# A change to a kernel

A Trainium2 kernel in raw Bass. Each change is traced through the code before it is run; then its result is given, and at the end why.

## The inputs

The reference program's inputs, by name, type and shape:

~~~text
x: float32 [2, 2048, 512]
ctx_768: float32 [2, 128, 384]
g_xattn: float32 [2]
g_ffn: float32 [2]
L0_xattn_Wq: float32 [512, 512]
L0_xattn_bq: float32 [512]
L0_xattn_Wkv: float32 [1024, 384]
L0_xattn_bkv: float32 [1024]
L0_xattn_Wo: float32 [512, 512]
L0_xattn_bo: float32 [512]
L0_ffn_w_router: float32 [512]
L0_ffn_W_qkv: float32 [1536, 512]
L0_ffn_W_out: float32 [512, 512]
L0_ffn_g1: float32 [512]
L0_ffn_g2: float32 [512]
L0_ffn_W1: float32 [1365, 512]
L0_ffn_W2: float32 [1365, 512]
L0_ffn_W3: float32 [512, 1365]
L1_xattn_Wq: float32 [512, 1024]
L1_xattn_Wk: float32 [384, 1024]
L1_xattn_Wv: float32 [384, 1024]
L1_xattn_Wo: float32 [1024, 512]
L1_xattn_bo: float32 [512]
L1_ffn_w1: float32 [2048, 512]
L1_ffn_conv_w: float32 [2048, 1, 3]
L1_ffn_conv_b: float32 [2048]
L1_ffn_w2: float32 [512, 2048]
~~~

## The kernel

This version passes the check below. Parts that the changes do not touch are left out, as marked.

~~~python
from contextlib import ExitStack, contextmanager
import numpy as np
import concourse.bass as bass
from concourse import mybir
ALU = mybir.AluOpType
ACT = mybir.ActivationFunctionType
AX = mybir.AxisListType
F32 = mybir.dt.float32
F32R = mybir.dt.float32r
BF16 = mybir.dt.bfloat16
I8 = mybir.dt.int8
I32 = mybir.dt.int32
P = 128
NB = 2
S = 2048
D = 512
KD = D // P
# ... lines 18 to 21 left out
TILE = 512
# ... lines 23 to 48 left out
def need(eng, sem, value):
    if not (isinstance(value, int) and value <= 0):
# ... lines 51 to 67 left out
def is_last(lap, par, n):
    return isinstance(lap, int) and 2 * lap + par >= STEPS - n
def tile_view(x):
    return x.rearrange("(b n c p) d -> b n p c d", b=NB, c=SUB, p=P)
def constants(nc, ctx, io):
# ... lines 73 to 81 left out
    made, loaded = ctx.enter_context(nc.semaphore("const_made")), ctx.enter_context(nc.semaphore("gates_loaded"))
# ... lines 83 to 110 left out
def context_tensors(nc, ctx, L):
    sb = lambda n, s, d: ctx.enter_context(nc.sbuf_tensor(L["name"] + n, s, d))
    kh, kl = (sb(n, [P, L["inner"] // P, NB, CTX], F32R) for n in ("k_high", "k_low"))
    return kh, kl, sb("V", [P, NB, L["inner"]], F32)
class ContextStage:
    def __init__(self, nc, ctx, sem, io, L, kept_tensors, ps):
        sb = lambda n, s: ctx.enter_context(nc.sbuf_tensor(L["name"] + n, s, F32))
        inner, MT = L["inner"], L["inner"] // P
        self.io, self.L, self.ps = io, L, ps
        self.kh, self.kl, self.V = kept_tensors
        self.cT, self.wk, self.wv = sb("ctxT", [P, KC, NB * CTX]), sb("wk", [P, KC, inner]), sb("wv", [P, KC, inner])
        self.kT = sb("kT", [P, MT, NB, CTX])
        if L["bias"]:
            self.bk, self.bv = sb("bk", [P, MT]), sb("bv", [P, inner])
        self.loaded, self.made, self.kept_k, self.kept_v, self.high, self.low = (
            sem("kv_" + n) for n in ("loaded", "made", "kept_k", "kept_v", "high", "low"))
        self.MT, self.NV = MT, NB * (inner // TILE)
        self.n_loads = 5 if L["bias"] else 3
    def load(self, sp):
        rows = lambda x: x.rearrange("(k p) n -> p k n", p=P)
        io, L = self.io, self.L
        sp.dma_start(self.cT[:, :, :], rows(io["ctxT"])).then_inc(self.loaded, 16)
        sp.dma_start(self.wk[:, :, :], rows(io[L["wk"]])).then_inc(self.loaded, 16)
        sp.dma_start(self.wv[:, :, :], rows(io[L["wv"]])).then_inc(self.loaded, 16)
        if L["bias"]:
            sp.dma_start(self.bk[:, :], io["bk0"]).then_inc(self.loaded, 16)
            sp.dma_start(self.bv[:, :], io["bv0"].rearrange("(a n) -> a n", a=1).to_broadcast([P, L["inner"]]))\
              .then_inc(self.loaded, 16)
    def multiply(self, pe):
        pe.wait_ge(self.loaded, 16 * self.n_loads)
        for n in range(self.MT + self.NV):
            if n >= 4:
                need(pe, self.kept_k, min(n - 3, self.MT))
                need(pe, self.kept_v, n - 3 - self.MT)
            for k in range(KC):
                if n < self.MT:
                    mm = pe.matmul(self.ps[:, n % 4, 0:NB * CTX], self.wk[:, k, n * P:(n + 1) * P],
                                   self.cT[:, k, :], start=k == 0, stop=k == KC - 1)
                else:
                    b, h = divmod(n - self.MT, self.NV // NB)
                    mm = pe.matmul(self.ps[:, n % 4, :], self.cT[:, k, b * CTX:(b + 1) * CTX],
                                   self.wv[:, k, h * TILE:(h + 1) * TILE], start=k == 0, stop=k == KC - 1)
            mm.then_inc(self.made, 1)
    def keep_k(self, act, tiles=None):
        for n in range(self.MT) if tiles is None else tiles:
            act.wait_ge(self.made, n + 1)
            src = self.ps[:, n % 4, 0:NB * CTX].rearrange("p (b c) -> p b c", b=NB)
            if self.L["bias"]:
                act.activation(self.kT[:, n, :, :], src, ACT.Identity, bias=self.bk[:, n:n + 1]).then_inc(self.kept_k, 1)
            else:
                act.activation(self.kT[:, n, :, :], src, ACT.Copy).then_inc(self.kept_k, 1)
    def high_k(self, act):
        act.wait_ge(self.kept_k, self.MT)
        act.activation(self.kh[:, :, :, :], self.kT[:, :, :, :], ACT.Copy).then_inc(self.high, 1)
    def keep_v_biased(self, dve):
        for n in range(self.NV):
            b, h = divmod(n, self.NV // NB)
            dve.wait_ge(self.made, self.MT + n + 1)
            cols = slice(h * TILE, (h + 1) * TILE)
            dve.tensor_tensor(self.V[:, b, cols], self.ps[:, (self.MT + n) % 4, :], self.bv[:, cols], ALU.add)\
               .then_inc(self.kept_v, 1)
    def keep_v(self, act, parts=None):
        for n in range(self.NV) if parts is None else parts:
            b, h = divmod(n, self.NV // NB)
            act.wait_ge(self.made, self.MT + n + 1)
            act.activation(self.V[:, b, h * TILE:(h + 1) * TILE], self.ps[:, (self.MT + n) % 4, :], ACT.Copy)\
               .then_inc(self.kept_v, 1)
    def low_k(self, pool):
        pool.wait_ge(self.high, 1)
        pool.tensor_tensor(self.kl[:, :, :, :], self.kT[:, :, :, :], self.kh[:, :, :, :].bitcast(F32), ALU.subtract)\
            .then_inc(self.low, 1)
def attention(nc, io, cst, L, context=None):
    dh, inner = L["dh"], L["inner"]
    QT = inner // P
    QG = QT // GROUPS
    HT = P // dh
    name = L["name"]
    scale = float(dh) ** -0.5
    tg = cst["gates"][:, L["gate"]:L["gate"] + 1]
    with stage_semaphores(nc, name) as sem, ExitStack() as ctx:
        sb = lambda n, s, d=F32: ctx.enter_context(nc.sbuf_tensor(name + n, s, d))
        kh, kl, V = context or context_tensors(nc, ctx, L)
        RING, OT = 2 * QG, QT // QG
        wqh, wql = sb("wq_high", [P, KD, inner], F32R), sb("wq_low", [P, KD, inner], F32R)
        woh, wol = sb("wo_high", [P, QT, D], F32R), sb("wo_low", [P, QT, D], F32R)
        bq, bo = sb("bq", [P, QT]), sb("bo", [P, D])
        X = sb("x", [P, SUB, D])
        R = [sb(f"res{i}", [P, SUB, D]) for i in range(2)]
        xt = [sb(f"xT{i}", [P, KD, P]) for i in range(2)]
        xh, xl = sb("xT_high", [P, KD, TILE], F32R), sb("xT_low", [P, KD, TILE], F32R)
        qh, ql = sb("q_high", [P, RING, TILE], F32R), sb("q_low", [P, RING, TILE], F32R)
        with ExitStack() as raw:
            sr = lambda n, s: raw.enter_context(nc.sbuf_tensor(name + n, s, F32))
            wq, wo = sr("wq_raw", [P, KD, inner]), sr("wo_raw", [P, QT, D])
        oT = sb("oT", [P, 2, 2, OT, TILE], F32R)
        oh, ol = [oT[:, i, 0, :, :] for i in range(2)], [oT[:, i, 1, :, :] for i in range(2)]
        of = sb("o", [P, TILE]) if QG == 1 else None
        pr = sb("probs", [P, HG, TILE])
        rz = sb("rz", [P, TILE])
        stats, mv = sb("stats", [P, SUB, BN]), sb("mv", [P, SUB, 2])
        var, rstd = sb("var", [P, SUB]), sb("rstd", [P, SUB])
        mx = sb("mx", [P, SUB, HG])
        m2 = sb("m2", [P, SUB, P], BF16)
        mT = sb("mT", [P, TILE], BF16)
        post = L["post"]
        if post == "route":
            wr = sb("w_router", [P, D])
            N2 = [sb(f"xn2_{i}", [P, SUB, D]) for i in range(2)]
            rt = [sb(f"router{i}", [P, SUB]) for i in range(2)]
            junk = sb("junk", [P, D])
            tgf = cst["gates"][:, 2:3]
        else:
            N2 = [sb(f"xq_{i}", [P, SUB, D], BF16) for i in range(2)]
            N8, xn = sb("xq8", [P, D], I8), sb("xn2", [P, D])
            am = sb("amax", [P, SUB])
            ra = sb("ramax", [P, SUB])
            rt = [sb(f"rs{i}", [P, SUB]) for i in range(2)]
            zb, zf = N2[1][0:1, 0, :], rt[1][0:1, 0:1]
            zeroed, edges = sem("zeroed"), sem("edges")
        st2, mv2 = sb("stats2", [P, SUB, BN]), sb("mv2", [P, SUB, 2])
        var2, rstd2 = sb("var2", [P, SUB]), sb("rstd2", [P, SUB])
        SC = ctx.enter_context(nc.psum_tensor(name + "SC", [P, HG, TILE], F32))
        PJ = ctx.enter_context(nc.psum_tensor(name + "PJ", [P, TILE], F32))
        stage = None if context else ContextStage(nc, ctx, sem, io, L, (kh, kl, V), SC)
        TX = ctx.enter_context(nc.psum_tensor(name + "TX", [P, KD, P], F32))
        OB = ctx.enter_context(nc.psum_tensor(name + "OB", [P, TILE], F32))
        ZB = ctx.enter_context(nc.psum_tensor(name + "ZB", [P, TILE], F32))
        first_banks = (PJ, OB, ZB)
        last_banks = (ZB[:, :], PJ[:, :])
        TXF = TX[:, :, :].rearrange("p k n -> p (k n)")
        mps = SC[:, HG - 1, 0:TILE // 2].bitcast(BF16)
        w_in, b_in = sem("w_in"), sem("b_in")
        sp_passed, dve_passed = sem("sp_passed"), sem("dve_passed")
        x_in, r_in = sem("x_in"), [sem(f"r_in{i}") for i in range(2)]
        wq_hi, wq_lo = sem("wq_high"), sem("wq_low")
        stored = [sem(f"stored{i}") for i in range(2)]
        wo_sc, wo_hi, wo_lo, bo_ok, m2z = (sem(n) for n in ("wo_scaled", "wo_high", "wo_low", "bo_scaled", "m2_zeroed"))
        ln_st, ln_mv, ln_var, ln_rs, ln_x = (sem(n) for n in ("ln_stats", "ln_mv", "ln_var", "ln_rstd", "ln_x"))
        x_tr, x_te, x_hi, x_lo = sem("x_transposed"), sem("xT_kept"), sem("xT_high"), sem("xT_low")
        q_mm, q_hi, q_ev = sem("q_made"), sem("q_high"), sem("q_ready")
        m_mm, m_mx, m_hi, m_lo, m_tr, m_te = (sem(n) for n in (
            "m_scores", "m_max", "m_hi", "m_lo", "m_transposed", "mT_ready"))
        s_mm, s_ex = sem("s_made"), sem("probs_ready")
        z_mm, pv, z_r = sem("z_made"), sem("pv_made"), sem("rz_ready")
        o_ok, o_hi, o_lo = sem("o_divided"), sem("oT_high"), sem("oT_low")
        z_ln, z_ex, z_t = sem("z_ln"), sem("rz_guess"), sem("z_times_guess")
        w_mm, fin, biased = sem("out_made"), sem("x_added"), sem("res_biased")
        p_st, p_mv, p_var, p_rs, p_xn, p_done = (sem(n) for n in (
            "post_stats", "post_mv", "post_var", "post_rstd", "post_xn", "post_done"))
        p_am, p_ra, p_i8, p_bf = (sem(n) for n in ("post_amax", "post_ramax", "post_int8", "post_bf16"))
        x_dr, out_dr = tile_view(io[L["x"]]), tile_view(io[L["out"]])
        def heads_of(t):
            return [(t * HT + r, slice(r * dh, (r + 1) * dh)) for r in range(HT)]
        slot = [g % HT * QG + g // HT for g in range(HG)]
        by_slot = lambda m: m.rearrange("p c (r t x) -> p c t r x", r=HT, t=QG)
        by_head = lambda m: m.rearrange("p c (t r) -> p c t r", t=QG)
        PV = P // HG
        UNITS = SUB * QG
        def q_ahead(lap, par, j):
            return (2 * lap + par, lap, par, j + 2) if j < 2 else (2 * lap + par + 1, lap + par, par ^ 1, j - 2)
        def has_q_ahead(lap, par, j):
            return j < 2 or not is_last(lap, par, 1)
        def out_units(lap, par, j):
            if QG == 1:
                return [(-1, 0, j, PJ[:, :] if j == 1 else TXF)]
            back, half = (-1, 1) if j < 2 else (0, 0)
            return [(back, half, 2 * (j % 2) + i, (ZB, PJ)[i][:, :]) for i in range(2)]
        def unit(n, half, c):
            return UNITS * n + SUB * half + c
        block = ctx.enter_context(nc.Block())
        @block.sync
        def _(sp):
            rows = lambda x: x.rearrange("(k p) n -> p k n", p=P)
            def load_x(lap, par):
                sp.dma_start(X[:, :, :], x_dr[par, lap]).then_inc(x_in, 16)
            load_x(0, 0)
            sp.dma_start(wq[:, :, :], rows(io[L["wq"]])).then_inc(w_in, 16)
            if L["bias"]:
                sp.dma_start(bq[:, :], io["bq0"]).then_inc(w_in, 16)
            if stage:
                stage.load(sp)
            sp.wait_ge(x_tr, SUB)
            load_x(0, 1)
            sp.dma_start(wo[:, :, :], rows(io[L["wo"]])).then_inc(b_in, 16)
            sp.dma_start(bo[:, :], io[L["bo"]].rearrange("(a n) -> a n", a=1).to_broadcast([P, D])).then_inc(b_in, 16)
            if post == "route":
                sp.dma_start(wr[:, :], io["w_router"].rearrange("(a n) -> a n", a=1).to_broadcast([P, D]))\
                  .then_inc(b_in, 16)
            if post == "quantise":
                sp.wait_ge(zeroed, 2)
                for b in range(NB):
                    for t in (0, S + 1):
                        sp.dma_start(io["xq_d"][b, t:t + 1, :], zb).then_inc(edges, 16)
                        sp.dma_start(io["rs_d"][b:b + 1, t:t + 1], zf).then_inc(edges, 16)
                sp.wait_ge(edges, 16 * 4 * NB)
            for par in range(2):
                sp.sem_inc(stored[par], 48)
            def store(lap, par):
                n = 2 * lap + par
                wait_apart(sp, p_done, SUB * (n + 1), sp_passed)
                sp.dma_start(out_dr[par, lap], R[par][:, :, :]).then_inc(stored[par], 16)
                if post == "route":
                    sp.dma_start(tile_view(io["xn2_d"])[par, lap], N2[par][:, :, :]).then_inc(stored[par], 16)
                    sp.dma_start(io["scores_d"].rearrange("(b n c p) -> b n p c", b=NB, c=SUB, p=P)[par, lap],
                                 rt[par][:, :], allow_slow_non_contiguous=True).then_inc(stored[par], 16)
                else:
                    sp.dma_start(padded_tile_view(io["xq_d"])[par, lap], N2[par][:, :, :]).then_inc(stored[par], 16)
                    sp.dma_start(io["rs_d"][:, 1:S + 1].rearrange("b (n c p) -> b n p c", c=SUB, p=P)[par, lap],
                                 rt[par][:, :], allow_slow_non_contiguous=True).then_inc(stored[par], 16)
            def step(lap, par):
                n = 2 * lap + par
                wait_apart(sp, stored[par], 48 * (lap + 1), sp_passed)
                sp.dma_start(R[par][:, :, :], x_dr[par, lap]).then_inc(r_in[par], 16)
                if not is_last(lap, par, 2):
                    wait_apart(sp, x_tr, SUB * (n + 2), sp_passed)
                    load_x(lap + 1, par)
                if not (isinstance(lap, int) and n == 0):
                    store(lap - 1 + par, par ^ 1)
            run_steps(sp, step, 2)
            store(LAPS - 1, 1)
            for par in range(2):
                sp.wait_ge(stored[par], 48 * (LAPS + 1))
        @block.gpsimd
        def _(pool):
            pool.memset(m2[:, :, :], 0.0).then_inc(m2z, 1)
            if post == "quantise":
                pool.memset(zb, 0.0).then_inc(zeroed, 1)
                pool.memset(zf, 0.0).then_inc(zeroed, 1)
            def ln_rstd(n):
                pool.wait_ge(ln_var, n + 1)
                pool.tensor_tensor(rstd[:, :], var[:, :], cst["minus_half"][:, :], ALU.pow).then_inc(ln_rs, 1)
            def low_x(n, c):
                pool.wait_ge(x_hi, SUB * n + c + 1)
                pool.tensor_tensor(xl[:, :, c * P:(c + 1) * P], xt[c % 2][:, :, :], xh[:, :, c * P:(c + 1) * P].bitcast(F32),
                                   ALU.subtract).then_inc(x_lo, 1)
            def low_o(n, par, j):
                pool.wait_ge(o_hi, QT * n + j + 1)
                pool.tensor_tensor(ol[par][:, j, :], of[:, :], oh[par][:, j, :].bitcast(F32), ALU.subtract)\
                    .then_inc(o_lo, 1)
            def post_rstd(n, c):
                pool.wait_ge(p_var, SUB * n + c + 1)
                pool.tensor_tensor(rstd2[:, c:c + 1], var2[:, c:c + 1], cst["minus_half"][:, 0:1], ALU.pow)\
                    .then_inc(p_rs, 1)
            def add_bias(lap, par, chunks):
                pool.wait_ge(r_in[par], 16 * (lap + 1))
                for c in chunks:
                    pool.tensor_tensor(R[par][:, c, :], R[par][:, c, :], bo[:, :], ALU.add).then_inc(biased, 1)
            ln_rstd(0)
            for c in range(SUB):
                low_x(0, c)
            if stage:
                stage.low_k(pool)
# ... lines 363 to 372 stand in the diff
                for j in range(GROUPS):
                    turn_x = j == 1 and not last
                    if turn_x:
                        low_x(n + 1, 0)
                    if turn_x and QG == 1:
                        low_x(n + 1, 1)
                    if QG == 1:
# ... lines 380 to 385 stand in the diff
                        add_bias(lap, par, (2, 3))
                    if turn_x:
                        low_x(n + 1, 2)
                        low_x(n + 1, 3)
                    if j == GROUPS - 1 and not is_last(lap, par, 2):
                        ln_rstd(n + 2)
                    if not first:
                        for back, half, c, bank in out_units(lap, par, j):
                            if half == QG - 1:
                                post_rstd(n + back, c)
            run_steps(pool, step, 2, front=2)
            for c in range(SUB):
                post_rstd(STEPS - 1, c)
        @block.scalar
        def _(act):
            def keep_xT(n, c):
                act.wait_ge(x_tr, SUB * n + c + 1)
                need(act, x_lo, SUB * n + c - 1)
                act.activation(xt[c % 2][:, :, :], TX[:, :, :], ACT.Copy).then_inc(x_te, 1)
                act.wait_ge(x_te, SUB * n + c + 1)
                if c == 0:
                    need(act, q_mm, QT * n)
                act.activation(xh[:, :, c * P:(c + 1) * P], xt[c % 2][:, :, :], ACT.Copy).then_inc(x_hi, 1)
            def keep_mT(k):
                act.wait_ge(m_tr, k + 1)
                act.activation(mT[:, :], mps, ACT.Copy).then_inc(m_te, 1)
            def keep_q(n, m, bank=PJ):
                act.wait_ge(q_mm, QT * n + m + 1)
                if L["bias"]:
                    act.activation(qh[:, m % RING, :], bank[:, :], ACT.Identity, bias=bq[:, m:m + 1]).then_inc(q_hi, 1)
                else:
                    act.activation(qh[:, m % RING, :], bank[:, :], ACT.Copy).then_inc(q_hi, 1)
            def guess_rz(n, j):
                k = GROUPS * n + j + 1
                need(act, o_ok, QT * n + QG * j)
                act.wait_ge(z_mm, k)
# ... lines 422 to 427 stand in the diff
                act.activation(oh[i][:, m, :], of[:, :] if QG == 1 else OB[:, :], ACT.Copy).then_inc(o_hi, 1)
            act.preload_act_table_set("natural_log_exp_and_others")
            for c in range(SUB):
                keep_xT(0, c)
            act.wait_ge(w_in, 32 if L["bias"] else 16)
            for k in range(KD):
                act.activation(wqh[:, k, :], wq[:, k, :], ACT.Copy).then_inc(wq_hi, 1)
            for m in range(RING):
                keep_q(0, m, first_banks[m % 3])
# ... lines 437 to 455 stand in the diff
                    qn, _, _, qj = q_ahead(lap, par, j)
                    more_q = has_q_ahead(lap, par, j)
                    turn_x = j == 1 and not last
                    if more_q:
                        keep_q(qn, QG * qj)
# ... lines 461 to 466 stand in the diff
                        keep_xT(n + 1, 2 - QG)
                    if turn_x and QG > 1:
                        high_o(n, par, j, 0)
                        keep_xT(n + 1, 1)
                    if turn_x and QG == 1:
                        high_o(n, par, j, 0)
                        keep_xT(n + 1, 2)
                    if not turn_x:
                        high_o(n, par, j, 0)
                    if j < GROUPS - 1 or not last:
                        keep_mT(GROUPS * n + j + 1)
                    if turn_x and QG > 1:
                        keep_xT(n + 1, 2)
                    if turn_x:
                        keep_xT(n + 1, 3)
                    if QG > 1:
                        high_o(n, par, j, 1)
            run_steps(act, step, 2, front=2)
        @block.tensor
        def _(pe):
            ident = cst["ident"]
            def transpose_x(n, c):
                pe.wait_ge(ln_x, SUB * n + c + 1)
                need(pe, x_te, SUB * n + c)
                if c == 0 and QG == 1:
                    need(pe, fin, unit(n - 2, 0, 1))
                for k in range(KD):
                    mm = pe.transpose(TX[:, k, :], X[:, c, k * P:(k + 1) * P], ident[:, :])
                mm.then_inc(x_tr, 1)
            def project_q(n, m, bank=PJ, banks=1):
                pe.wait_ge(x_hi, SUB * (n + 1))
                pe.wait_ge(x_lo, SUB * (n + 1))
                need(pe, q_ev, QT * n + m + 1 - banks)
                for k in range(KD):
                    for w, x in ((wqh, xh), (wql, xh), (wqh, xl)):
                        mm = pe.matmul(bank[:, :], w[:, k, m * P:(m + 1) * P], x[:, k, :],
                                       start=k == 0 and x is xh and w is wqh, stop=k == KD - 1 and x is xl)
                mm.then_inc(q_mm, 1)
            def project_out(i, k0, c, bank, part, parts):
                for k in range(part * OT // parts, (part + 1) * OT // parts):
                    for o, w in ((oh, woh), (oh, wol), (ol, woh)):
                        mm = pe.matmul(bank, o[i][:, k, c * P:(c + 1) * P], w[:, k0 + k, :],
                                       start=k == 0 and o is oh and w is woh, stop=k == OT - 1 and o is ol)
                if part == parts - 1:
                    mm.then_inc(w_mm, 1)
            def scores_for_max(n, par, j):
                pe.wait_ge(q_ev, QT * n + QG * (j + 1))
                for t in range(QG):
                    i = QG * j + t
                    for c in range(SUB):
                        toks = slice(c * P, (c + 1) * P)
                        for g, f in heads_of(t):
                            mm = pe.matmul(SC[:, g, toks], qh[f, i % RING, toks], kh[f, i, par, :], start=True, stop=True)
                mm.then_inc(m_mm, 1)
            def turn_maxima(k):
                pe.wait_ge(m_lo, k + 1)
                for c in range(SUB):
                    mm = pe.transpose(mps[:, c * P:(c + 1) * P], m2[:, c, :], cst["identb"][:, :])
                mm.then_inc(m_tr, 1)
            def weigh(n, par, j, t):
                if t:
                    pe.wait_ge(o_lo, QT * n + QG * j + t)
                elif QG > 1:
                    need(pe, o_lo, QT * n + QG * j)
                for g in range(HG):
                    v = (HG * j + g) * dh + t * PV
                    mm = pe.matmul(OB[g * PV:(g + 1) * PV, :], V[:, par, v:v + PV], pr[:, g, :],
                                   start=True, stop=True)
                mm.then_inc(pv, 1)
            for c in range(SUB):
                transpose_x(0, c)
            pe.wait_ge(wq_hi, KD)
            pe.wait_ge(wq_lo, KD)
            for m in range(RING):
                project_q(0, m, first_banks[m % 3], 3)
            if stage:
                stage.multiply(pe)
                pe.wait_ge(stage.kept_v, stage.NV)
                pe.wait_ge(stage.low, 1)
            scores_for_max(0, 0, 0)
            turn_maxima(0)
            def step(lap, par):
                n = 2 * lap + par
                first = isinstance(lap, int) and n == 0
                last = is_last(lap, par, 1)
                for j in range(GROUPS):
# ... lines 553 to 564 left out
                    units = [] if first and j < 2 or first and QG == 1 else out_units(lap, par, j)
# ... lines 566 to 592 left out
                    if more and (QG > 1 or first):
                        turn_maxima(GROUPS * n + j + 1)
                    for u, (back, half, c, bank) in enumerate(units):
                        if first and j == 2 and u == 0 or not first and j == 0 and u == 0:
                            pe.wait_ge(wo_lo, QT)
                        i, k0 = (par ^ 1, 0) if QG == 1 else (half, OT * half)
                        pe.wait_ge(o_lo, QT * (n + back) + OT * (half + 1))
# ... lines 600 to 630 left out
            for c in range(SUB):
                u = unit(STEPS - 1, QG - 1, c)
                pe.wait_ge(fin, u if c == 0 else max(u - 1, unit(STEPS - 1, QG - 1, 0)))
                project_out(1, OT * (QG - 1), c, last_banks[c % 2], 0, 1)
        @block.vector
        def _(dve):
# ... lines 637 to 645 left out
            def ln_apply(n):
                dve.wait_ge(ln_rs, n + 1)
                for c in range(SUB):
                    dve.tensor_scalar(X[:, c, :], X[:, c, :], mv[:, c, 0:1], rstd[:, c:c + 1],
                                      ALU.subtract, ALU.mult).then_inc(ln_x, 1)
# ... lines 651 to 665 left out
            def route(n, lap, par, c):
# ... lines 667 to 670 left out
                dve.tensor_scalar(N2[par][:, c, :], R[par][:, c, :], mv2[:, c, 0:1], rstd2[:, c:c + 1],
                                  ALU.subtract, ALU.mult).then_inc(p_xn, 1)
# ... lines 673 to 677 left out
            def quantise(n, lap, par, c):
# ... lines 679 to 682 left out
                dve.tensor_scalar(xn[:, :], R[par][:, c, :], mv2[:, c, 0:1], rstd2[:, c:c + 1],
                                  ALU.subtract, ALU.mult).then_inc(p_xn, 1)
# ... lines 685 to 696 left out
            finish = route if post == "route" else quantise
            def keep_q_low(n, m, bank=PJ):
                dve.wait_ge(q_hi, QT * n + m + 1)
                r = m % RING
                if L["bias"]:
                    dve.scalar_tensor_tensor(out=ql[:, r, :], in0=bank[:, :], scalar=bq[:, m:m + 1],
                                             in1=qh[:, r, :].bitcast(F32), op0=ALU.add, op1=ALU.subtract)\
                       .then_inc(q_ev, 1)
                else:
                    dve.tensor_tensor(ql[:, r, :], bank[:, :], qh[:, r, :].bitcast(F32), ALU.subtract)\
# ... lines 707 to 709 left out
            for k in range(KD):
                dve.wait_ge(wq_hi, k + 1)
                dve.tensor_tensor(wql[:, k, :], wq[:, k, :], wqh[:, k, :].bitcast(F32), ALU.subtract).then_inc(wq_lo, 1)
# ... lines 713 to 717 left out
            def maxima(k):
# ... lines 719 to 726 left out
                dve.tensor_tensor(m[:, :, :, :, 1], by_head(mx[:, :, :]), m[:, :, :, :, 0], ALU.subtract).then_inc(m_lo, 1)
# ... lines 728 to 736 left out
            def low_o(n, j, t):
                m = (QG * j + t) % OT
                dve.wait_ge(o_hi, QT * n + QG * j + t + 1)
                dve.tensor_tensor(ol[j // 2][:, m, :], OB[:, :], oh[j // 2][:, m, :].bitcast(F32), ALU.subtract)\
                   .then_inc(o_lo, 1)
            def refine_rz(k):
# ... lines 743 to 745 left out
                dve.scalar_tensor_tensor(out=rz[:, :], in0=ZB[:, :], scalar=2.0, in1=rz[:, :], op0=ALU.subtract,
# ... lines 747 to 749 left out
            def step(lap, par):
                n = 2 * lap + par
                first = isinstance(lap, int) and n == 0
                ahead, last = not is_last(lap, par, 2), is_last(lap, par, 1)
                back1 = (n - 1, lap - 1 + par, par ^ 1)
                for j in range(GROUPS):
# ... lines 756 to 773 left out
                    if QG > 1 and not first and j in (1, 2):
                        for c in (2 * j - 2, 2 * j - 1):
                            finish(*back1, c)
                    for back, half, c, bank in [] if first and (QG == 1 or j < 2) else out_units(lap, par, j):
# ... lines 778 to 780 left out
                    if QG == 1 and not first and j:
# ... lines 782 to 786 left out
                if not first and QG == 1:
# ... lines 788 to 793 left out
LAYER0 = dict(name="A_", dh=32, inner=512, bias=True, gate=0, wk="WkT0", wv="WvT0", wq="WqT0", wo="WoT0", bo="bo0",
              x="x", out="x1_d", post="route")
LAYER1 = dict(name="D_", dh=64, inner=1024, bias=False, gate=1, wk="Wk1", wv="Wv1", wq="Wq1", wo="Wo1", bo="bo1",
              x="x1_d", out="x3_d", post="quantise")
# ... lines 798 to 817 left out
WH = WP // 2
# ... lines 819 to 851 left out
def round_piece(act, wb, i):
    act.wait_ge(wb["loaded"][i % 2], 16 * (WH + i // 2 + 1))
    act.activation(wb["raw"][i % 2][:, :], wb["raw"][i % 2][:, :], ACT.Identity, bias=wb["magic"][:, :],
                   scale=wb["inv"][:, i // WH:i // WH + 1]).then_inc(wb["rounded"], 1)
def cap_piece(dve, wb, i):
    raw = wb["raw"][i % 2][:, :]
    dve.wait_ge(wb["rounded"], i + 1)
    dve.tensor_scalar(raw, raw, ROUND, 1.0, ALU.subtract, ALU.min).then_inc(wb["capped"], 1)
# ... lines 860 to 867 left out
def choose_tokens(nc, io, cst, idx, xs, base, prefetch, context):
    NC = S // P
    ON_ACT = 6
    with stage_semaphores(nc, "B_") as sem, ExitStack() as ctx:
# ... lines 872 to 876 left out
        before, places = sb("before", [P, P]), sb("places", [P, CAP])
# ... lines 878 to 882 left out
        loaded, rows, turned, cols = sem("consts"), sem("rows"), sem("turned"), sem("cols")
# ... lines 884 to 888 left out
        with nc.Block() as block:
            @block.sync
            def _(sp):
                sp.dma_start(s_rc[:, :], io["scores_d"].rearrange("(c p) -> c p", p=P)).then_inc(rows, 16)
                for b in range(NB):
                    sp.dma_start(s_row[:, b, :], io["scores_d"][b * S:(b + 1) * S].rearrange("(a n) -> a n", a=1)
                                 .to_broadcast([P, S])).then_inc(rows, 16)
# ... lines 896 to 901 left out
            def _(pe):
                pe.wait_ge(rows, 16 * (1 + NB))
# ... lines 904 to 957 left out
            def _(act):
                def compare(b):
                    for i, c in enumerate(range(NC - ON_ACT, NC)):
                        n = b * NC + c
                        for side, (cols_, scale, bias, sign) in enumerate((
# ... lines 963 to 965 left out
                            act.activation(ahead[:, cols_], s_row[:, b, cols_], ACT.Relu, bias=bias[:, n:n + 1],
                                           scale=scale).then_inc(relus, 1)
                            act.wait_ge(relus, k + 1)
                            act.activation(marks[:, cols_], ahead[:, cols_], ACT.Sign, scale=sign,
# ... lines 970 to 990 left out
def choice_layer(nc, io, cst, context, mean):
    NS = NB * HALVES
    HD = D // H
    QT = D // P
    scale = float(HD) ** -0.5
    tgf = cst["gates"][:, 2:3]
    with stage_semaphores(nc, "C_") as sem, ExitStack() as ctx:
# ... lines 998 to 1004 left out
        w_in = sem("weights_in")
        def prefetch(sp):
            rows = lambda x: x.rearrange("(k p) n -> p k n", p=P)
            for n, g in enumerate(("g1", "g2")):
                sp.dma_start(gf[:, n, :], io[g].rearrange("(a n) -> a n", a=1).to_broadcast([P, D])).then_inc(w_in, 16)
            sp.dma_start(maskf[:, :, :], io["c_masks"]).then_inc(w_in, 16)
            sp.dma_start(wqkv[:, :, :], rows(io["WqkvT"])).then_inc(w_in, 16)
            sp.dma_start(wout[:, :, :], rows(io["WoutT"])).then_inc(w_in, 16)
            sp.dma_start(w1[:, :, :], rows(io["W1T"])).then_inc(w_in, 16)
            sp.dma_start(w2[:, :, :], rows(io["W2T"])).then_inc(w_in, 16)
# ... lines 1015 to 1047 left out
        with nc.Block() as block:
            @block.vector
            def _(dve):
                dve.wait_ge(w_in, 16 * 7)
                norm_dve(dve, xs, 0, "1", stat, ve, sc, out)
                dve.tensor_copy(mask[:, :, :], maskf[:, :, :]).then_inc(ve, 1)
                for n in range(QT):
                    dve.wait_ge(ev, n + 1)
                    dve.tensor_tensor(ql[:, n, :], PS[:, n, :], qh[:, n, :].bitcast(F32), ALU.subtract)\
                       .then_inc(q_low, 1)
            @block.gpsimd
            def _(pool):
                norm_pool(pool, ve, sc)
                for part in (*kzh, *kzl):
                    pool.memset(part[:, :, :].bitcast(F32), 0.0).then_inc(kz_zero, 1)
            @block.tensor
            def _(pe):
                pe.wait_ge(w_in, 16 * 7)
# ... lines 1066 to 1081 left out
            def _(act):
                for k in range(KD):
                    act.wait_ge(turned, k + 1)
                    act.activation(hT[:, k, :], PS[:, k, :], ACT.Copy).then_inc(kept, 1)
                for n in range(3 * QT):
                    act.wait_ge(made, n + 1)
                    out = qh[:, n, :] if n < QT else kv[:, n - QT, :]
                    act.activation(out, PS[:, n % 8, :], ACT.Copy).then_inc(ev, 1)
# ... lines 1090 to 1100 left out
        rows = lambda g: slice(g * HD, (g + 1) * HD)
        with nc.Block() as block:
# ... lines 1103 to 1109 left out
            def _(pe):
# ... lines 1111 to 1127 left out
                for n, (b, j) in enumerate(units):
# ... lines 1129 to 1151 left out
                    for out, lhs in ((ZB, lambda f, h: cst["ones"][:, 0:HD]), (OB, lambda f, h: V[:, b * HALVES + h, f])):
                        for g in range(HG):
                            f = slice((j * HG + g) * HD, (j * HG + g + 1) * HD)
                            pe.matmul(out[rows(g), :], lhs(f, 0), pr[:, g, 0:CAP], start=True, stop=True)
                            mm = pe.matmul(out[rows(g), P:CAP], lhs(f, 1), pr[:, g, CAP:W], start=False, stop=True,
# ... lines 1157 to 1159 left out
            def _(act):
                def split_k(n):
                    b, j = units[n]
                    for g in range(HG):
                        act.activation(kzh[n % 2][rows(g), g, :], kT[rows(g), j, b * CAP:(b + 1) * CAP], ACT.Copy)\
# ... lines 1165 to 1167 left out
                for n in range(len(units)):
                    act.wait_ge(m_tr, n + 1)
                    act.activation(mT[:, :], mps, ACT.Copy).then_inc(m_te, 1)
                    for g in range(HG):
                        act.wait_ge(s_mm, HG * n + g + 1)
                        need(act, pv, n)
                        act.activation(pr[:, g, :], PS[:, g, 0:W], ACT.Exp, scale=scale).then_inc(s_ex, 1)
# ... lines 1175 to 1179 left out
            def _(pool):
                for n, (b, j) in enumerate(units):
                    if n >= 2:
                        pool.wait_ge(s_mm, HG * (n - 1))
                    for g in range(HG):
                        pool.wait_ge(kz_h, HG * n + g + 1)
                        need(pool, kz_l, HG * n + g)
                        pool.tensor_tensor(kzl[n % 2][rows(g), g, :], kT[rows(g), j, b * CAP:(b + 1) * CAP],
                                           kzh[n % 2][rows(g), g, :].bitcast(F32), ALU.subtract).then_inc(kz_l, 1)
            @block.vector
            def _(dve):
                def maxima(n):
# ... lines 1192 to 1201 left out
                    dve.tensor_tensor(d[:, :, :, 1], mx[:, :, :], d[:, :, :, 0], ALU.subtract).then_inc(m_lo, 1)
# ... lines 1203 to 1216 left out
        with nc.Block() as block:
# ... lines 1218 to 1250 left out
            def _(act):
                for k in range(KD):
                    act.wait_ge(turned, k + 1)
                    act.activation(hT[:, k, :], PS[:, k, :], ACT.Copy).then_inc(kept, 1)
# ... lines 1255 to 1328 left out
def ternary_layer(nc, io, cst, mean):
    tg = cst["gates"][:, 3:4]
    with stage_semaphores(nc, "E_") as sem, ExitStack() as ctx:
# ... lines 1332 to 1519 left out
        def _(act):
            def keep_xT(n, half):
                act.wait_ge(x_tr, 2 * n + half + 1)
                act.activation(XT[n % 2][:, 2 * half:2 * half + 2, :], TX[:, :, :], ACT.Copy).then_inc(x_te, 1)
            def to_bf16(n, c):
# ... lines 1525 to 1527 left out
                act.activation(yb[:, :, toks], y8[:, :, toks], ACT.Copy).then_inc(qb, 1)
            def products(n, p):
# ... lines 1530 to 1532 left out
                act.activation(U[i % 2][:, 1, :], hs[i % NBUF][:, 1, 1:TILE + 1], ACT.Copy,
                               scale=cw[:, 2 * p + 1, 1:2]).then_inc(co, 1)
# ... lines 1535 to 1537 left out
                act.activation(Y[n % 2][:, 2 * p, :], hs[i % NBUF][:, 0, 0:TILE], ACT.Copy,
                               scale=cw[:, 2 * p, 0:1]).then_inc(tl, 1)
                m = 2 * p + 1
                act.activation(Y[n % 2][:, m, :], hs[i % NBUF][:, 1, 0:TILE], ACT.Identity,
                               bias=cb[:, m:m + 1], scale=cw[:, m, 0:1]).then_inc(tl, 1)
            def unit_out(n):
                act.wait_ge(un_ok, n + 1)
                need(act, o_ok, SUB * (n - 1))
                act.activation(f2[n % 2][:, :], un[:, :], ACT.Copy, scale=mg[:, :]).then_inc(f_ok, 1)
# ... lines 1547 to 1553 left out
            act.activation(XH[:, :, :], ht, ACT.Copy).then_inc(xh_ok, 1)
            act.activation(rsh[:, :], hr, ACT.Copy).then_inc(xh_ok, 1)
# ... lines 1556 to 1573 left out
        def _(dve):
            def scale(n, p):
# ... lines 1576 to 1621 left out
            dve.tensor_scalar(mg[:, :], mean[:, 1:2], tg, None, ALU.mult).then_inc(cw_ok, 1)
# ... lines 1623 to 1627 left out
            for n in range(STEPS + 2):
                for p in range(MP):
# ... lines 1630 to 1632 left out
                    if n < STEPS:
                        scale(n, p)
# ... lines 1635 to 1660 left out
    arrays, io = {}, {}
# ... lines 1662 to 1664 left out
        io[name] = nc.dram_tensor(f"in_{name}", a.shape, mybir.dt.from_np(a.dtype), kind="ExternalInput").ap()
# ... lines 1666 to 1668 left out
        io[name] = nc.dram_tensor(name, shape, dt, kind="Internal").ap()
# ... lines 1670 to 1673 left out
~~~

## The check

Each version is built for the chip and then run in the instruction-level simulator with its race detector on. The run must end, and the outputs must be finite and agree with the reference within bounds. A version can fail by a data race, a semaphore race, a deadlock, NaN or inf, wrong values, a read of memory that it has not written, or a refusal by the build. The simulator fills memory that was never written with NaN and refuses most reads of bytes that still belong to an earlier tile.

## Change 1, to the kernel above

~~~diff
--- before.py
+++ after.py
@@ -363,10 +363,11 @@
             ln_rstd(1)
             pool.wait_ge(b_in, 48 if post == "route" else 32)
             pool.tensor_scalar(bo[:, :], bo[:, :], tg, None, ALU.mult).then_inc(bo_ok, 1)
-            for k in range(QT):
-                pool.wait_ge(wo_hi, k + 1)
-                pool.tensor_tensor(wol[:, k, :], wo[:, k, :], woh[:, k, :].bitcast(F32), ALU.subtract).then_inc(wo_lo, 1)
             pool.wait_ge(bo_ok, 1)
+            def low_wo(part):
+                for k in range(part * QT // 2, (part + 1) * QT // 2):
+                    pool.wait_ge(wo_hi, k + 1)
+                    pool.tensor_tensor(wol[:, k, :], wo[:, k, :], woh[:, k, :].bitcast(F32), ALU.subtract).then_inc(wo_lo, 1)
             def step(lap, par):
                 n = 2 * lap + par
                 first, last = isinstance(lap, int) and n == 0, is_last(lap, par, 1)
@@ -380,6 +381,8 @@
                         low_o(n, par, j)
                     if turn_x and QG > 1:
                         low_x(n + 1, 1)
+                    if first and j < 2:
+                        low_wo(j)
                     if j == 0:
                         add_bias(lap, par, (0, 1))
                     if j == QG:
@@ -422,6 +425,13 @@
                 act.activation(rz[:, :], ZB[:, :], ACT.Ln).then_inc(z_ln, 1)
                 act.wait_ge(z_ln, k)
                 act.activation(rz[:, :], rz[:, :], ACT.Exp, scale=-1.0).then_inc(z_ex, 1)
+            def split_wo(part):
+                act.wait_ge(b_in, 48 if post == "route" else 32)
+                for k in range(part * QT // 2, (part + 1) * QT // 2):
+                    act.activation(wo[:, k, :], wo[:, k, :], ACT.Copy, scale=tg).then_inc(wo_sc, 1)
+                for k in range(part * QT // 2, (part + 1) * QT // 2):
+                    act.wait_ge(wo_sc, k + 1)
+                    act.activation(woh[:, k, :], wo[:, k, :], ACT.Copy).then_inc(wo_hi, 1)
             def high_o(n, par, j, t):
                 i, m = par if QG == 1 else j // 2, (QG * j + t) % OT
                 act.wait_ge(o_ok, QT * n + QG * j + t + 1)
@@ -437,19 +447,14 @@
             if stage:
                 stage.keep_k(act)
                 stage.high_k(act)
-            act.wait_ge(b_in, 48 if post == "route" else 32)
-            for k in range(QT):
-                act.activation(wo[:, k, :], wo[:, k, :], ACT.Copy, scale=tg).then_inc(wo_sc, 1)
             keep_mT(0)
-            for k in range(QT):
-                act.wait_ge(wo_sc, k + 1)
-                act.activation(woh[:, k, :], wo[:, k, :], ACT.Copy).then_inc(wo_hi, 1)
             act.wait_ge(wq_lo, KD)
-            act.wait_ge(wo_lo, QT)
             def step(lap, par):
                 n = 2 * lap + par
                 last = is_last(lap, par, 1)
                 for j in range(GROUPS):
+                    if isinstance(lap, int) and (n, j) == ((1, 0) if QG == 1 else (0, 2)):
+                        act.wait_ge(wo_lo, QT)
                     for g in range(HG):
                         act.wait_ge(s_mm, H * n + HG * j + g + 1)
                         act.activation(pr[:, g, :], SC[:, g, :], ACT.Exp, scale=scale).then_inc(s_ex, 1)
@@ -461,6 +466,8 @@
                     if turn_x and QG == 1:
                         keep_xT(n + 1, 0)
                     guess_rz(n, j)
+                    if isinstance(lap, int) and n == 0 and j < 2:
+                        split_wo(j)
                     if QG > 1 and more_q:
                         keep_q(qn, QG * qj + 1)
                     if turn_x:
~~~

### Trace

1. The hunks, in order.
 - Pool prologue: the loop writing `wol` from `wo` and `woh` (wait `wo_hi`, increment `wo_lo`) leaves the prologue and becomes `low_wo(part)`, half of QT per call. The `bo_ok` wait stays.
 - Pool step: `low_wo(j)` for `first and j < 2`, after `low_o` and `low_x(n + 1, 1)`, before `add_bias`.
 - ACT: new `split_wo(part)` waits `b_in`, scales `wo` in place (`wo_sc`), writes `woh` (`wo_hi`).
 - ACT prologue: both `wo` loops, their `b_in` wait and the `wo_lo` wait go; `wq_lo` stays.
 - ACT step: `act.wait_ge(wo_lo, QT)` at (n, j) = (1, 0) for QG = 1, at (0, 2) otherwise.
 - ACT step: `split_wo(j)` after `guess_rz(n, j)` for n = 0, j < 2.

2. Constants. The GROUPS line is left out, but `q_ahead` (j + 2 for j < 2, otherwise j - 2 in the next step) gives GROUPS = 4. Layer A: inner 512, QT = 4, QG = 1, OT = 4. Layer D: inner 1024, QT = 8, QG = 2, OT = 4. The halves cover k = 0,1 / 2,3 in A and 0..3 / 4..7 in D. `wo_hi` and `wo_lo` still end at QT, and each wait of k + 1 meets the k-th increment. Counts close.

3. Can the moved waits deadlock?
 - Layer A, n = 0, j = 0: ACT runs `guess_rz`, `split_wo(0)` (`wo_hi` = 2), `high_o` (`o_hi` = 1). Pool runs `low_o` (needs `o_hi` 1), then `low_wo(0)` (needs `wo_hi` 2).
 - At j = 1 ACT runs `keep_xT(1, 0)`, `guess_rz`, `split_wo(1)`, `keep_xT(1, 1)`, `high_o`, `keep_xT(1, 2)`, and later `keep_xT(1, 3)`. The last two need `x_lo` 5 and 6. Pool gives both with `low_x(1, 0)` and `low_x(1, 1)`, before `low_o` and `low_wo(1)`. ACT's wait at (1, 0) for `wo_lo` 4 follows all of this.
 - Layer D: Pool at j = 1 does `low_x(1, 0)`, `low_x(1, 1)`, `low_wo(1)`, bringing `wo_lo` to 8. ACT waits for 8 only at j = 2, and PE waits `wo_lo` at j = 2. `split_wo(1)` precedes `high_o`, and nothing printed there waits on j = 2.
 No cycle appears in the printed lines.

4. Are `woh` and `wol` ready for PE? `pe.wait_ge(wo_lo, QT)` stands before the first output unit: A at n = 1, j = 0, D at n = 0, j = 2. Each `low_wo` instruction waits `wo_hi`, so `wo_lo` = QT also implies `woh` is complete. `split_wo` reads `wo` after `b_in` 48 or 32, the same totals as before. The ACT in-place scale is followed by a `wo_sc` wait. Closed.

5. What did the removed early `wo_lo` wait and the early Pool loop protect? `wq` and `wo` are entered on `with ExitStack() as raw`, which closes before `oT` is allocated. Bass deallocates a tensor when its context exits, so `oT` is placed where the raw weights were.
 - Layer D, bytes from the start of that area: `wq` = 4 x 1024 x 4 = 16384, at 0..16383; `wo` = 8 x 512 x 4 = 16384, at 16384..32767.
 - `oT` = 2 x 2 x 4 x 512 x 4 = 32768. Each block is 8192: `oh[0]` at 0, `ol[0]` at 8192, `oh[1]` at 16384, `ol[1]` at 24576.
 - In D the index is `j // 2`, so `oh[1]` and `ol[1]`, which cover `wo`, are first written at j = 2. ACT waits `wo_lo` 8 there, and DVE's `low_o` follows through `o_hi`. Layer D is guarded. `pr` and later tensors lie past 32768 and miss the raw area.

6. The same sum for layer A: `wq` = 4 x 512 x 4 = 8192, at 0..8191; `wo` = 8192, at 8192..16383. `oT` is again 32768. So `oh[0]` covers `wq`, `ol[0]` covers `wo` exactly, and `oh[1]`, `ol[1]` cover neither. `ol[0][:, k, :]` and `wo[:, k, :]` are both at 8192 + 2048k. With QG = 1 the index is `par`, so `ol[0]` is written at n = 0, not at n = 1. The ACT wait at (1, 0) comes a whole step after that, and the writer is Pool, not ACT.

7. Does Pool itself keep the order? Before the change all four subtractions preceded any `low_o` in Pool's program. Afterwards, n = 0, j = 0 runs:
 - `pool.wait_ge(o_hi, QT * n + QG * j + t ...)` in its Pool form, `QT * n + j + 1` = 1, then `tensor_tensor(ol[par][:, j, :], of[:, :], ...)`, which writes bytes 8192..10239;
 - `low_wo(0)`, k = 0: `pool.wait_ge(wo_hi, 1)`, then `tensor_tensor(wol[:, 0, :], wo[:, 0, :], ...)`, which reads bytes 8192..10239.
 The read meant for the scaled weight now follows an overwrite by the attention residue. The first expression quoted above mixes in DVE's form; Pool's line is `pool.wait_ge(o_hi, QT * n + j + 1)`, with the same value 1.

8. Is that write at least ordered with the read? The write increments `o_lo`; Pool waits only `wo_hi` before the read. `wo_hi` 1 comes from ACT's `split_wo(0)`, which precedes `high_o` and so cannot carry completion of `low_o`. No Pool wait on `o_lo` stands between. The Trainium skill's GPSIMD reference says that completion gates what waits on an instruction's semaphore and does not hold back the next Pool instruction. It reports stale reads only across different cores, and these partitions are the same core's; but no semaphore orders the pair. The kernel treats its own Pool read-after-write as needing a wait: `bo` is followed by `pool.wait_ge(bo_ok, 1)`.

9. Other chunks in A. k = 1 is read in `low_wo(0)`, before `low_o(0, 0, 1)` writes it at j = 1. k = 2 and 3 are read in `low_wo(1)` at j = 1, before `low_o` at j = 2 and 3. ACT's accesses to `wo[:, 0, :]` precede `high_o`, whose `o_hi` releases Pool. Only k = 0's read follows its overwrite.

10. Consequence for values if execution went on: `wol[:, 0, :]` becomes about `ol - woh`, nearly -`woh`, so with `(oh, woh)` and `(oh, wol)` the first chunk's contribution almost cancels. Layer A's output would be grossly wrong but finite. Reading the bytes too early would give the right number, so the result depends on an unordered pair.

11. Weighing. Layer D, counts and progress hold. Layer A fails on every schedule: Pool's write of `ol[0][:, 0, :]` and its read of `wo[:, 0, :]` share bytes with no semaphore between. Since the race detector is on, the unordered access is met at n = 0, j = 0, before any output is compared. The forecast is a data race.

Verdict before the run: it fails with a data race (chance of passing: 4 in 100).

### Result

The version failed with a data race.

~~~text
RaceCondition: Single-core race (core 0)
READ(A_wo_raw) without proper synchronization with prior op WRITE(A_oT) which is Pool instruction #25, but this READ is only synchronized with Pool instructions through #24.
Prior Instruction I-253 :  PL TensorTensor wait:S[A_oT_high]>=1 out=[dt.float32r@A_oT_set+2048:[[8192, 128], [1, 512]]] in=[dt.float32@A_o_set:[[512, 128], [1, 512]], dt.float32@A_oT_set:[[8192, 128], [1, 512]]] op=AluOpType.subtract  update:S[A_oT_low]++1
Current Instruction I-255 :  PL TensorTensor wait:S[A_wo_high]>=1 out=[dt.float32r@A_wo_low_set:[[2048, 128], [1, 512]]] in=[dt.float32@A_wo_raw_set:[[2048, 128], [1, 512]], dt.float32@A_wo_high_set:[[2048, 128], [1, 512]]] op=AluOpType.subtract  update:S[A_wo_low]++1
~~~

## Trying a fix

Steps 7 and 8 found this fault. Pool instruction #25, I-253, is `low_o` writing `A_oT` from element 2048, byte 8192. I-255 is `low_wo(0)` reading chunk 0 of `A_wo_raw` there, waiting only `A_wo_high`. This repair reads before overwriting and orders that pair.

~~~diff
--- before.py
+++ after.py
@@ -369,4 +369,5 @@
                     pool.wait_ge(wo_hi, k + 1)
                     pool.tensor_tensor(wol[:, k, :], wo[:, k, :], woh[:, k, :].bitcast(F32), ALU.subtract).then_inc(wo_lo, 1)
+                pool.wait_ge(wo_lo, (part + 1) * QT // 2)
             def step(lap, par):
                 n = 2 * lap + par
@@ -378,10 +379,10 @@
                     if turn_x and QG == 1:
                         low_x(n + 1, 1)
+                    if first and j < 2:
+                        low_wo(j)
                     if QG == 1:
                         low_o(n, par, j)
                     if turn_x and QG > 1:
                         low_x(n + 1, 1)
-                    if first and j < 2:
-                        low_wo(j)
                     if j == 0:
                         add_bias(lap, par, (0, 1))
~~~

In layer A `low_wo(0)` now reads chunks 0 and 1 and waits for `wo_lo` 2 before `low_o` writes chunk 0; `low_wo(1)` does the same with 4 before chunk 1. ACT issues `split_wo(j)` before `high_o` and needs no `low_wo` until its later `wo_lo` wait, so no printed cycle forms. Layer D keeps its order against `wo`. The risk is a wait in a left-out line or a race that the first one hid; a pass is likely. Chance of passing: 88 in 100.

The patched version passed the check.

The pass confirms that reading before `low_o` with a `wo_lo` wait satisfies the check; the patched version was not run on a chip. It cures the fault and keeps the deferral. In layer D the wait is extra order. "needs no `low_wo` until its later `wo_lo` wait" holds only directly: there `keep_xT(1, 3)` needs `x_lo` 6 from `low_x(1, 1)`, now behind `low_wo(1)`. Neither hunk was tested alone.

## Why change 1 failed

The deciding rule comes from the message: Pool's program order alone does not synchronise two of its instructions that share bytes. Before the change, all the subtractions ran in Pool's prologue, and ACT's `act.wait_ge(wo_lo, QT)` preceded every `o_hi` that releases `low_o`.

A chip would be harmed too: by the Trainium skill's GPSIMD reference, each core finishes its share of one instruction before the next, so `wol` is likely formed from overwritten bytes.

The trace in hindsight. The forecast was right, and by the true cause, which steps 6 to 8 found. Recounted, the layouts in steps 5 and 6 hold, as do the `x_lo` values 5 and 6 in step 3. Step 7's first quote is not Pool's line, as the step itself then says. Step 2 inferred GROUPS = 4 from `q_ahead`, its definition being left out. The result settles step 8's doubt: the checker does not take Pool's program order as ordering. Step 9 clears chunks 1 to 3 by that same program order; the patched version puts a `wo_lo` wait between those reads and the later writes. Step 10's near cancellation was not run.

To carry over. When work on a raw buffer is moved later and a later tensor reuses its bytes, compute the overlap for each layer's shapes and check that the new wait precedes the first write to each overlapped part, on every writing engine.
